# A change to a kernel

A Trainium2 kernel in Tile. Each change is traced through the code before it is run; then its result is given, and at the end why.

## The inputs

The reference program's inputs, by name, type and shape:

~~~text
x: float32 [8, 64, 64, 96]
L0_conv_in_proj_w: float32 [384, 96]
L0_conv_conv_w: float32 [192, 1, 3, 3]
L0_conv_conv_b: float32 [192]
L0_conv_x_proj_w: float32 [4, 38, 192]
L0_conv_dt_projs_w: float32 [4, 192, 6]
L0_conv_dt_projs_b: float32 [4, 192]
L0_conv_A_logs: float32 [768, 16]
L0_conv_Ds: float32 [768]
L0_conv_norm_g: float32 [192]
L0_conv_norm_b: float32 [192]
L0_conv_out_proj_w: float32 [96, 192]
L1_conv_in_proj_w: float32 [96, 384]
L1_conv_conv_w: float32 [192, 1, 3, 3]
L1_conv_conv_b: float32 [192]
L1_conv_x_proj_w: float32 [192, 38]
L1_conv_dt_proj_w: float32 [6, 192]
L1_conv_dt_proj_b: float32 [192]
L1_conv_A_log: float32 [192, 16]
L1_conv_D_skip: float32 [192]
L1_conv_out_proj_w: float32 [192, 96]
L1_conv_ln_g: float32 [192]
L1_conv_ln_b: float32 [192]
~~~

## The kernel

This version passes the check below. Parts that the changes do not touch are left out, as marked.

~~~python
import math
from contextlib import ExitStack, contextmanager
import concourse.bass as bass
import concourse.tile as tile
from concourse import mybir
from concourse._compat import with_exitstack
F32 = mybir.dt.float32
AF = mybir.ActivationFunctionType
ALU = mybir.AluOpType
PSUM = bass.MemoryType.PSUM
LATE = "in0", "in1", "cw0", "cw1", "cb0", "cb1", "spread", "pick"
NB, HH, WW, C = 8, 64, 64, 96
L = HH * WW
NH = 2
D = NH * C
N, R, K = 16, 6, 4
T = 1024
NT = L // T
MM = 512
SUB = T // MM
P = 128
Q = 4
GC = 32
GS = P // GC
# ... lines 25 to 31 stand in the diff
SETS = 4
AHEAD_BC = 4
PER = NG * NS
HEAD = 160
HN = K * HEAD
HEADS = HEAD, 40, 24, 16
OFFSETS = [2 * sum(HEADS[:i]) for i in range(len(HEADS))]
BLOCK = 2 * sum(HEADS)
HT = 2 * BLOCK
# ... lines 41 to 44 left out
def two_ss2d_layers(ctx: ExitStack, tc: tile.TileContext, t: dict, out: bass.AP):
    nc = tc.nc
    const = ctx.enter_context(tc.tile_pool(name="const", bufs=1))
    keep = ctx.enter_context(tc.tile_pool(name="keep", bufs=1))
    dram = ctx.enter_context(tc.tile_pool(name="dram", bufs=1, space=bass.MemoryType.DRAM))
    small = ctx.enter_context(tc.tile_pool(name="small", bufs=2))
    psum = psum_y = None
    @contextmanager
    def rotating(sums=2):
        nonlocal psum, psum_y
        with (
            tc.tile_pool(name="psum", bufs=2, space=PSUM) as psum,
            tc.tile_pool(name="psum_y", bufs=sums, space=PSUM) as psum_y,
# ... lines 58 to 93 left out
    for l in range(2):
        taps.append(const.tile([C + 1, NH, 9, C], F32, name=f"taps{l}"))
        nc.gpsimd.memset(taps[l][C:], 0.0)
        with tc.tile_pool(name="setup", bufs=1) as pool:
# ... lines 98 to 131 left out
            nc.tensor.matmul(got[name][:C, 0:1], w["group"], src, start=True, stop=True)
# ... lines 133 to 137 left out
        def tiny(out, src, func=AF.Identity, **more):
# ... lines 139 to 161 left out
        stages, got = group_norm_stages(st, bank)
        nc.scalar.preload_act_table_set("natural_log_exp_and_others")
        for stage in stages:
# ... lines 165 to 168 left out
    def padded(pool, name, first=True, rows=HH + 2):
# ... lines 170 to 193 left out
        def by_pe(r):
            ps = bank("ps_cv")
            for tap in range(9):
                nc.tensor.matmul(
                    ps[:C, :],
                    w[f"tap{l}"][:, tap, :],
                    tap_of(xn, r, step, tap),
                    start=tap == 0,
                    stop=tap == 8,
                )
            bias = w[f"cb{l}"][:, 0:1]
            at = slice(r * WW, (r + step) * WW)
            nc.scalar.activation(xc[:, 0, at], ps[:C, :], AF.Silu, bias=bias)
# ... lines 207 to 259 left out
        rows = T // WW
# ... lines 261 to 276 left out
        rows = T // WW
        at = xn[:, 1 + i * rows : 1 + (i + 1) * rows, 1 : 1 + WW]
        src = grid(x1T[:, i * T : (i + 1) * T])
        nc.vector.tensor_scalar(at, src, norm[0], norm[1], ALU.subtract, ALU.mult)
    def conv_second(x1T, st, xc, staged=None):
        with (
            tc.tile_pool(name="conv", bufs=1) as pool,
            tc.tile_pool(name="pmm", bufs=4, space=PSUM) as pmm,
            tc.tile_pool(name="ptap", bufs=1, space=PSUM) as ptap,
        ):
            bank = lambda name: pmm.tile([P, MM], F32, tag="mm", name=name)
# ... lines 288 to 303 left out
    def local(ap, by_column, start, n):
        if not by_column:
            return ap[:, start : start + n]
        cols = ap.rearrange("p (a b) -> p b a", b=T // HH)
        return cols[:, start // HH : (start + n) // HH, :]
# ... lines 309 to 311 left out
        far, far_col = xc_far[b]
        nc.sync.dma_start(far[:, h, at], v)
        rows = slice(at.start // WW, at.stop // WW)
# ... lines 315 to 320 left out
        t0 = unit["t0"]
        unit["u"] = upool.tile([C, NH, T], F32, name="u")
        src = xc_far[b][unit["column"]]
        nc.sync.dma_start(unit["u"], src[:, :, t0 : t0 + T])
    def skip_term(unit, h, y):
        t0 = unit["t0"]
        nc.scalar.mul(y[:, h, t0 : t0 + T], unit["u"][:, h, :], w["dsum0"][:, h : h + 1])
    def like(ap, by_column):
        return ap.rearrange("p (a b) -> p a b", b=HH) if by_column else ap
    def scan_parts(b):
        units, jobs, sets = [], [], []
        for k in range(K):
            order = range(NT) if k < 2 else range(NT - 1, -1, -1)
            for nth, i in enumerate(order):
# ... lines 335 to 337 left out
                for h in range(NH):
                    jobs.append(dict(unit=unit, h=h))
                    for g in range(NG):
                        group = dict(unit=unit, job=jobs[-1], h=h, g=g)
                        sets += [
                            dict(unit=unit, group=group, i=i, first=h == g == i == 0)
                            for i in range(NS)
                        ]
        if b >= 1:
            unit, more_jobs, more = short_parts(b - 1)
            units, jobs, sets = units + [unit], jobs + more_jobs, sets + more
        x_dbl = [dram.tile([2 * ROWS, L], F32, name=f"x_dbl{c}", bufs=2) for c in "rc"]
        return units, jobs, sets, x_dbl
    def short_parts(b):
        unit = dict(short=True, nth=None, n=HT, b=b)
        jobs, sets = [], []
        for h in range(NH):
            jobs.append(dict(unit=unit, h=h))
            for g in range(NG):
                group = dict(unit=unit, job=jobs[-1], h=h, g=g)
                sets.append(dict(unit=unit, group=group, i=0, first=False))
        return unit, jobs, sets
    def scan_rows(b, y, parts, plan, rows, beside):
# ... lines 361 to 366 stand in the diff
            tc.tile_pool(name="pacc", bufs=1, space=PSUM) as pacc,
            tc.tile_pool(name="pmisc", bufs=1, space=PSUM) as pmisc,
        ):
            units, jobs, sets, x_dbl = parts
            total = len(sets)
# ... lines 372 to 378 stand in the diff
                for n in range(-AHEAD, max(total + 4, max(plan, default=0) + 1)):
                    at = lambda i: sets[n + i] if 0 <= n + i < total else None
                    m, j = divmod(n + 1, PER)
                    if j == 0 and 0 <= m < len(jobs):
                        stages = []
                        if m + 2 < len(jobs):
                            prepare = short_ready if jobs[m + 2]["unit"]["short"] else ready_by_time
                            stages += prepare(x_dbl, jobs[m + 2], arena, pmisc)
                            unit = jobs[m + 2]["unit"]
                            if not unit["short"] and unit["k"] == 0:
                                h = jobs[m + 2]["h"]
                                stages.append((14, lambda u=unit, h=h: skip_term(u, h, y)))
                        if m // NH + 2 < len(units):
                            unit = units[m // NH + 2]
                            if m % NH == 0 and not unit["short"]:
                                stages.append((6, lambda u=unit: load_u(b, u)))
# ... lines 395 to 413 stand in the diff
                    read_out(at(-1), work)
                    early(at(2), work)
                    late = (n + 1) % NS == 0
                    if not late:
                        collect(at(-3), y, pacc)
                    for stage in plan.pop(n, []):
                        stage()
                    if late:
# ... lines 422 to 425 left out
    def place(i, k):
        start = k // 2 * BLOCK + OFFSETS[i] + k % 2 * HEADS[i]
        return slice(start, start + HEADS[i])
    def head_of(i, k):
        return slice(0, HEADS[i]) if k < 2 else slice(HEAD - HEADS[i], HEAD)
    def extend(ap):
        pairs = ap.rearrange("p (d a) -> p d a", d=2)
        for i in range(1, NS):
            for d in range(2):
                src = pairs[:, d, : 2 * HEAD].rearrange("p (k a) -> p k a", a=HEAD)
                dst = blocks(ap, i)[:, d, :].rearrange("p (k a) -> p k a", a=HEADS[i])
                nc.scalar.copy(dst, src[:, :, head_of(i, 2 * d)])
    def load_channels(rep, src):
        for s in range(GS):
            nc.sync.dma_start(rep[GC * s : GC * (s + 1)], src)
    def load_states(rep, src):
        for s in range(GS):
# ... lines 443 to 457 stand in the diff
    def replicate(s, x_dbl, loads):
        if s and s["group"]["h"] == 0 and s["group"]["g"] == 0 and not s["unit"]["short"]:
# ... lines 460 to 466 stand in the diff
    def replicate_short(s, c, loads):
        if s and s["unit"]["short"] and s["group"]["h"] == 0 and s["group"]["g"] == 0:
            unit = s["unit"]
            rep = loads.tile([P, T], F32, tag="bc_rep", name=f"{c}_rep", bufs=ring(s))
            unit[c, 0] = rep[:, :HT]
            at = R if c == "b" else R + N
# ... lines 473 to 478 stand in the diff
        src = x_dbl[k % 2][k // 2 * ROWS :, t0 : t0 + T]
        nc.sync.dma_start(unit["x_dbl"][: R + 1, :], src[: R + 1, :])
    def projection(x_dbl, unit, piece, pmisc):
        k, t0, col = unit["k"], unit["t0"], unit["column"]
        kept = x_dbl[k % 2]
        def product(s):
            at = slice(s * MM, (s + 1) * MM)
            unit["ps"] = pmisc.tile([P, MM], F32, tag="mm", name="ps_proj0")
            for hh in range(NH):
                nc.tensor.matmul(
                    unit["ps"][: 2 * ROWS, :],
                    w["wx0"][:, k % 2, hh, :],
                    local(unit["u"][:, hh, :], col, s * MM, MM),
# ... lines 492 to 494 left out
        def take(s):
            if s == 0:
                unit["x_dbl"] = piece.tile([2 * ROWS, T], F32, name="x_dbl0")
            nc.scalar.activation(
                unit["x_dbl"][:, s * MM : (s + 1) * MM],
                unit["ps"][: 2 * ROWS, :],
                AF.Identity,
                bias=w["one_rows"],
            )
            if s == SUB - 1:
                nc.sync.dma_start(kept[:, t0 : t0 + T], unit["x_dbl"])
        if k >= 2:
            return [(6, lambda: low_rows(x_dbl, unit, piece))]
        return [
            (2, lambda: product(0)),
            (3, lambda: take(0)),
            (3, lambda: product(1)),
            (4, lambda: take(1)),
# ... lines 513 to 528 stand in the diff
        halves = [slice(s * MM, (s + 1) * MM) for s in range(SUB)]
        def argument(s):
            job["ps"] = pmisc.tile([P, MM], F32, tag="mm", name="ps_dt0")
            nc.tensor.matmul(
                job["ps"][:C, :],
                w["dtw0"][:, k, h * C : (h + 1) * C],
                unit["x_dbl"][: R + 1, halves[s]],
                start=True,
                stop=True,
            )
        def parts(s):
            if s == 0:
                job["dt"] = piece.tile([C, T], F32, name="dt0")
                job["z"] = piece.tile([C, T], F32, name="z0")
            nc.scalar.activation(job["dt"][:, halves[s]], job["ps"][:C, :], AF.Relu)
            nc.scalar.activation(job["z"][:, halves[s]], job["ps"][:C, :], AF.Abs)
        def exponential():
            nc.scalar.activation(job["z"], job["z"], AF.Exp, scale=-1.0)
        def logarithm():
            job["ln"] = piece.tile([C, T], F32, name="ln0")
            nc.scalar.activation(job["ln"], job["z"], AF.Ln, bias=1.0)
        def rounded():
            job["dtu"] = piece.tile([C, T], F32, name="dtu0")
            nc.scalar.activation(job["dtu"], job["z"], AF.Identity, bias=1.0)
        def rounding():
            nc.scalar.activation(job["dtu"], job["dtu"], AF.Identity, bias=1.0, scale=-1.0)
        def sums():
            z, ln = job["z"], job["ln"]
            nc.vector.tensor_tensor(z, z, job["dtu"], ALU.add)
            nc.vector.tensor_tensor(ln, ln, z, ALU.add)
            nc.vector.tensor_tensor(ln, ln, job["dt"], ALU.add)
            job["dt"] = ln
        return [
            (0, lambda: argument(0)),
            (1, lambda: parts(0)),
            (1, lambda: argument(1)),
            (2, lambda: parts(1)),
            (3, exponential),
            (4, rounded),
            (5, rounding),
            (6, logarithm),
            (10, sums),
            (13, lambda: take_product(job)),
            (15, lambda: store_deltas(job)),
        ]
    def ready_by_time(x_dbl, job, arena, pmisc):
        unit, h = job["unit"], job["h"]
# ... lines 576 to 581 left out
        def argument(s):
            ps = pmisc.tile([P, MM], F32, tag="mm", name="ps_dt0")
            job["ps"] = ps[:, : BLOCKS * C].rearrange("p (j c) -> p j c", c=C)
            for j in range(BLOCKS):
                at = (s * BLOCKS + j) * P
                nc.tensor.matmul(
                    job["ps"][:, j, :],
                    unit["x_dbl"][: R + 1, at : at + P],
                    w["dtw0"][:, k, h * C : (h + 1) * C],
                    start=True,
                    stop=True,
                )
        def parts(s):
            if s == 0:
                job["z"], job["relu"] = term(0), term(1)
            nc.scalar.activation(of(s, "relu"), job["ps"], AF.Relu)
            nc.scalar.activation(of(s, "z"), job["ps"], AF.Abs)
        def exponential():
            nc.scalar.activation(job["z"], job["z"], AF.Exp, scale=-1.0)
        def rounded():
            job["e"] = term(2)
            nc.scalar.activation(job["e"], job["z"], AF.Identity, bias=1.0)
        def rounding():
            nc.scalar.activation(job["e"], job["e"], AF.Identity, bias=1.0, scale=-1.0)
        def logarithm():
# ... lines 607 to 610 left out
        def total(s):
            job["ps"] = pmisc.tile([P, MM], F32, tag="mm", name="ps_sp0")
            for j in range(BLOCKS):
                for i, name in enumerate(("z", "e", "ln", "relu")):
                    nc.tensor.matmul(
                        job["ps"][:C, j * P : (j + 1) * P],
                        job[name][:, s * BLOCKS + j, :],
                        w["whole_eye"],
                        is_transpose=True,
                        start=i == 0,
                        stop=i == 3,
# ... lines 622 to 647 stand in the diff
        def product(s):
            unit["ps"] = pmisc.tile([P, MM], F32, tag="mm", name="ps_short")
            at = halves[s]
            for hh in range(NH):
                nc.tensor.matmul(
                    unit["ps"][: R + 2 * N, : at.stop - at.start],
# ... lines 654 to 658 left out
        def take(s):
            if s == 0:
                unit["x_dbl"] = piece.tile([2 * ROWS, T], F32, name="x_dbl0")
            at, m = halves[s], R + 2 * N
            nc.scalar.copy(unit["x_dbl"][:m, at], unit["ps"][:m, : at.stop - at.start])
            if s == 1:
                unit["far"] = dram.tile([m, HT], F32, name="x_dbl1_short", bufs=2)
                nc.sync.dma_start(unit["far"], unit["x_dbl"][:m, :HT])
# ... lines 667 to 672 left out
    def short_ready(x_dbl, job, arena, pmisc):
        unit, h = job["unit"], job["h"]
        halves = [slice(d * BLOCK, (d + 1) * BLOCK) for d in range(2)]
        def bank(s, name):
            job["ps"] = pmisc.tile([P, MM], F32, tag="mm", name=name)
# ... lines 678 to 681 left out
        def argument(s):
            job["v"] = bank(s, "ps_dt1")
            lhs = w["dtw1"][:, 0, h * C : (h + 1) * C]
            nc.tensor.matmul(job["v"], lhs, unit["x_dbl"][:R, halves[s]], start=True, stop=True)
        def parts(s):
            if s == 0:
                job["dt"], job["z"] = tile_of("dt0"), tile_of("z0")
            bias = w["dtb1"][:, 0, h : h + 1]
            nc.scalar.activation(job["dt"][:, halves[s]], job["v"], AF.Relu, bias=bias)
            nc.scalar.activation(job["z"][:, halves[s]], job["v"], AF.Abs, bias=bias)
# ... lines 692 to 694 left out
            job["dtu"] = tile_of("dtu0")
# ... lines 696 to 703 left out
        def total(s):
            job["v"] = bank(s, "ps_sp1")
            for i, term in enumerate(("z", "dtu", "ln", "dt")):
                nc.tensor.matmul(
                    job["v"],
                    w["eye"],
                    job[term][:, halves[s]],
                    start=i == 0,
                    stop=i == 3,
                )
        def delta(s):
            nc.scalar.copy(job["ln"][:, halves[s]], job["v"])
        def product():
            nc.gpsimd.tensor_tensor(job["dtu"], job["ln"], xs[unit["b"]][:, h, :], ALU.mult)
# ... lines 718 to 723 left out
                job["cum"] = tile_of("dt0")
# ... lines 725 to 728 left out
        def lowest():
            extend(job["cum"])
            last = small.tile([C, NS * K], F32, name="last_short")
            for i in range(NS):
                for d in range(2):
# ... lines 734 to 737 left out
                    nc.scalar.activation(
# ... lines 739 to 741 left out
                        scale=w["least1"][:, h, i : i + 1],
# ... lines 743 to 746 left out
        def store():
# ... lines 748 to 752 left out
            for c in ("dt", "dtu", "cum"):
                job[f"{c}_far"] = dram.tile([C, HT], F32, name=f"{c}_short", bufs=3)
                nc.sync.dma_start(job[f"{c}_far"], job[c])
        return [
            (1, lambda: argument(0)),
            (2, lambda: parts(0)),
            (2, lambda: argument(1)),
            (3, lambda: parts(1)),
            (3, exponential),
            (4, logarithm),
            (4, rounded),
            (5, rounding),
            (6, lambda: total(0)),
            (7, lambda: delta(0)),
            (7, lambda: total(1)),
            (8, lambda: delta(1)),
            (8, lambda: running(1)),
            (8, lambda: again(0)),
            (9, product),
            (9, lambda: running(0)),
            (10, lowest),
            (11, store),
# ... lines 775 to 784 stand in the diff
            for i in range(NS):
                rate = w["a1"][:, column(s) + i :][:, :1]
                src = blocks(s["group"]["dt"], i)
                nc.scalar.activation(blocks(s["decay"], i), src, AF.Exp, scale=rate)
            return
        rate = s["unit"]["k"] * (D // GC * NS) + column(s)
        rate = w["a0"][:, rate : rate + 1]
        nc.scalar.activation(s["decay"], s["group"]["dt"], AF.Exp, scale=rate)
    def gate(s):
        if s and s["unit"]["short"]:
            for i in range(NS):
                rate = w["a1_half"][:, column(s) + i :][:, :1]
                cum = blocks(s["group"]["cum"], i)
                nc.scalar.activation(cum, cum, AF.Tanh, bias=half_log, scale=rate)
    def drive(s, short, pdrive):
        if s and s["i"] == 0 and s["unit"]["short"] == short:
            s["group"]["drive"] = pdrive.tile([P, T], F32, name="drive")[:, : s["unit"]["n"]]
            nc.scalar.copy(s["group"]["drive"], s["group"]["dtu"])
    def early(s, work):
        if s and by_gpsimd(s):
            s["buf"] = work.tile([P, T], F32, name="set", bufs=SETS)[:, : s["unit"]["n"]]
            b = s["unit"]["b", s["i"]]
            nc.gpsimd.tensor_tensor(s["buf"], s["group"]["dtu"], b, ALU.mult)
# ... lines 808 to 818 stand in the diff
                buf, s["group"]["cum"], 1.0, buf, ALU.add, ALU.mult
            )
            for d in (slice(0, BLOCK), slice(HT - 1, BLOCK - 1, -1)):
                nc.vector.tensor_tensor_scan(
                    buf[:, d], s["decay"][:, d], buf[:, d], 0.0, ALU.mult, ALU.add
                )
            return
        s["last"] = state[:, column(s) : column(s) + 1]
# ... lines 827 to 833 stand in the diff
        )
    def keep_state(s):
        if s and not s["unit"]["short"] and s["unit"]["nth"] < NT - 1:
            nc.scalar.copy(s["last"], s["buf"][:, edge(s["unit"])])
    def read_out(s, work):
        if s:
            s["out"] = work.tile([P, T], F32, name="out", bufs=4)[:, : s["unit"]["n"]]
            nc.gpsimd.tensor_tensor(s["out"], s["buf"], s["unit"]["c", s["i"]], ALU.mult)
    def collect(s, y, pacc):
        if not s:
            return
        unit, group = s["unit"], s["group"]
        h, g = group["h"], group["g"]
        if s["i"] == 0:
            group["acc"] = pacc.tile([P, MM], F32, name="acc0")
        if unit["short"]:
            for k in range(K):
                for i in range(NS):
                    nc.tensor.matmul(
                        group["acc"][GC * k : GC * (k + 1), head_of(i, k)],
# ... lines 854 to 857 left out
                        skip_group_check=True,
# ... lines 859 to 861 left out
        parts = [(group["acc"][GC * a : GC * (a + 1), :n], a * n) for a in range(Q)]
# ... lines 863 to 872 left out
        for acc, at in parts:
# ... lines 874 to 884 left out
        unit, h, g = s["unit"], s["group"]["h"], s["group"]["g"]
# ... lines 886 to 902 left out
    def conv_beside(plan, pmisc, pool, edged, l, src, far, norm, starts, ends=None):
        rows = MM // WW
# ... lines 905 to 922 left out
                job["ps"] = pmisc.tile([P, MM], F32, tag="mm", name="ps_conv")
# ... lines 924 to 939 left out
        def store(job, c, h):
# ... lines 941 to 951 left out
            full, part = divmod(HEAD, HH)
            at = slice(c * rows, (c + 1) * rows)
            dst = segment(1)[:, : full * HH].rearrange("p (a b) -> p a b", b=HH)
            nc.scalar.copy(dst[:, :, at], by_col[:, :full, :])
            dst = segment(3)[:, part:].rearrange("p (a b) -> p a b", b=HH)
# ... lines 957 to 962 left out
        for c in range(L // MM):
            put(max(starts[2 * c][0] - 8, -1), load, c)
            put(max(starts[2 * c][0] - 4, 1), normalize, c)
            for h in range(NH):
                job = {}
                step, counts, wait = starts[2 * c + h]
                first = 0
                for n in counts:
                    put(step, products, job, c, h, first, n)
                    first += n
                    step += 1
                assert first == 9
                put(step, curve, job)
                put(step + wait, product, job)
                put(step + wait + 1, store, job, c, h)
        if ends is not None:
            for h in range(NH):
                put(step + wait + 2 + h, extend, ends[:, h, :])
    def windows(first, n, b):
        found = []
# ... lines 983 to 997 stand in the diff
            plan = {}
            edged = pool.tile([C + 1, MM // WW + 2, WW + 2], F32, name="edged")
            nc.gpsimd.memset(edged[:C], 0.0)
            nc.gpsimd.memset(edged[C:], 1.0)
            if b >= 1:
                xc1_far[b - 1] = dram.tile([C, NH, L], F32, name="xc1_far", bufs=2)
                xs[b - 1] = pool.tile([C, NH, HT], F32, name="x_short")
                conv_beside(
                    plan, pmisc, pool, edged, 1, x1[b - 1], xc1_far[b - 1], norm1[b - 1],
                    windows(0, 16, b), xs[b - 1],
                )
            if b + 1 < NB:
                far_maps(b + 1)
                conv_beside(
                    plan, pmisc, pool, edged, 0, t["x"][b + 1], b + 1, norm0[b + 1],
# ... lines 1013 to 1016 left out
    def states_rep(x_dbl, n, piece):
        far = dram.tile(list(x_dbl.shape), F32, name="x_dbl1_far")
        nc.sync.dma_start(far, x_dbl)
        reps = []
        for c, at in (("b", R), ("c", R + N)):
            reps.append(piece.tile([P, NS, n], F32, name=f"{c}_rep1"))
# ... lines 1023 to 1025 left out
    def segments(ap):
        by_col = ap.rearrange("p (a b) -> p b a", b=WW)
        full, part = divmod(HEAD, HH)
# ... lines 1029 to 1036 left out
    def scan_last(b, xc):
        unit, jobs, sets = short_parts(b)
        unit["ring"] = 4
        with (
            tc.tile_pool(name="piece", bufs=1) as piece,
            tc.tile_pool(name="loads", bufs=2) as loads,
            tc.tile_pool(name="work", bufs=2) as work,
        ):
            xs[b] = piece.tile([C, NH, HT], F32, name="x_short")
            for h in range(NH):
                for k, at, src in segments(xc[:, h, :]):
                    dst = xs[b][:, h, place(0, k)][:, at]
                    nc.vector.tensor_copy(shaped(dst, src), src)
                extend(xs[b][:, h, :])
            with tc.tile_pool(name="pmisc", bufs=4, space=PSUM) as pmisc:
                for _, stage in short_projection(None, unit, piece, pmisc):
                    stage()
                arena = piece.tile([P, 4 * T], F32, name="arena")
                for job in jobs:
                    for _, stage in short_ready(None, job, arena, pmisc):
                        stage()
                for h in range(NH):
                    for i in range(NT):
                        at = xc[:, h, i * T : (i + 1) * T]
                        nc.vector.tensor_scalar(
                            at, at, w["dsum1"][:, h : h + 1], None, ALU.mult
                        )
            with (
                tc.tile_pool(name="pslot", bufs=2, space=PSUM) as pslot,
                tc.tile_pool(name="pdrive", bufs=1, space=PSUM) as pdrive,
                tc.tile_pool(name="pacc", bufs=2, space=PSUM) as pacc,
                tc.manual_schedule(),
            ):
# ... lines 1070 to 1079 stand in the diff
                    collect(at(-2), xc, pacc)
                    add_sums(at(-3), xc)
    def add_sums(s, y):
        if not s:
            return
        h, g = s["group"]["h"], s["group"]["g"]
        for k, at, dst in segments(y[GC * g : GC * (g + 1), h, :]):
            part = shaped(s["group"]["acc"][GC * k : GC * (k + 1), at], dst)
            nc.vector.scalar_tensor_tensor(dst, part, 0.5, dst, ALU.mult, ALU.add)
    def scan_phase(l, xc, y):
        with tc.tile_pool(name="piece", bufs=1) as piece, tc.tile_pool(
            name="work", bufs=NS
        ) as work:
            load_late(piece, "spread")
            jobs = []
            for k in range(K):
                order = range(NT) if k < 2 else range(NT - 1, -1, -1)
                for nth, i in enumerate(order):
                    for h in range(NH):
                        jobs.append(dict(k=k, nth=nth, t0=i * T, h=h))
# ... lines 1100 to 1107 left out
    def prepare(l, xc, jobs, n, states, piece):
        job = jobs[n]
        k, nth, t0, h = job["k"], job["nth"], job["t0"], job["h"]
        first, last = nth == 0, nth == NT - 1
# ... lines 1112 to 1116 left out
                states["cum"] = piece.tile([C, NH], F32, name="cstate")
# ... lines 1118 to 1120 left out
            ps = psum.tile([P, T], F32, tag="ps", name="ps_proj")
# ... lines 1122 to 1130 left out
            x_dbl = piece.tile([m, T], F32, name="x_dbl", bufs=1)
# ... lines 1132 to 1136 left out
        ps = psum.tile([P, T], F32, tag="ps", name="ps_dt")
# ... lines 1138 to 1147 left out
        dtu = piece.tile([C, T], F32, name="dtu")
# ... lines 1149 to 1153 left out
        nc.scalar.activation(z, z, AF.Exp, scale=-1.0)
# ... lines 1155 to 1157 left out
        nc.scalar.activation(z, ln, AF.Exp, scale=-1.0)
# ... lines 1159 to 1169 left out
            cum = piece.tile([C, T], F32, name="cum")
# ... lines 1171 to 1182 left out
    def ordered(ap, job):
        return ap[:, ::-1] if job["backward"] else ap
# ... lines 1185 to 1187 left out
        rep = psum.tile([P, T], F32, tag="ps", name="ps_rep")
# ... lines 1189 to 1198 left out
        col = (job["h"] * NG + g) * NS
        rates = [w[f"a{l}"][:, job["kw"] * (D // GC * NS) + col + i :][:, :1] for i in range(NS)]
        decay, hidden = ([work.tile([P, T], F32, name=x) for _ in range(NS)] for x in "dh")
        rep = spread(job["dt"], g)
        for i in range(NS):
            nc.scalar.activation(decay[i], rep, AF.Exp, scale=rates[i])
        rep = spread(job["cum"], g)
        for i in range(NS):
            nc.scalar.activation(hidden[i], rep, AF.Sigmoid, bias=log_eps, scale=rates[i])
        rep = spread(job["dtu"], g)
# ... lines 1209 to 1234 left out
    def out_phase(*streams, plan=None, brief=None):
        with (
            tc.tile_pool(name="final", bufs=1) as pool,
            tc.tile_pool(name="pmm", bufs=2, space=PSUM) as pmm,
            tc.tile_pool(name="pvar", bufs=2, space=PSUM) as pvar,
            tc.tile_pool(name="pz", bufs=2, space=PSUM) as pz,
            tc.tile_pool(name="prow", bufs=1, space=PSUM) as prow,
# ... lines 1242 to 1266 left out
                ps = pmm.tile([P, MM], F32, tag="mm", name="ps_zb")
# ... lines 1268 to 1293 left out
                    ps = pz.tile([P, MM], F32, name="ps_z")
# ... lines 1295 to 1382 left out
    def finish_second(norm, y, chunk, dst):
        def done(i, ps, x):
            nc.vector.tensor_tensor(x, ps, x, ALU.add)
            return lambda: nc.scalar.dma_start(dst[:, i * MM : (i + 1) * MM], x)
# ... lines 1387 to 1395 left out
    def first_norm(b, bank):
        st = stats_tile()
        with tc.tile_pool(name="stats", bufs=2) as pool:
            for i in range(L // MM):
                piece = pool.tile([C, MM], F32, name="x_st")
                nc.sync.dma_start(piece, t["x"][b][:, i * MM : (i + 1) * MM])
                chunk_stats(st, i, piece)
        return group_norm(st, bank)
    def first_deltas(b, load, pool, bank):
# ... lines 1405 to 1412 stand in the diff
        with tc.tile_pool(name="pfirst", bufs=2, space=PSUM) as pfirst:
            bank = lambda name: pfirst.tile([P, MM], F32, tag="mm", name=name)
            with tc.tile_pool(name="map0", bufs=1, side="right") as pool0:
                xc = pool0.tile([C, NH, L], F32, name="xc0")
                with tc.tile_pool(name="first", bufs=1) as pool:
                    norm0[0] = conv_first(t["x"][0], xc, pool, bank)
                def load(unit):
                    unit["u"] = upool.tile([C, NH, T], F32, name="u")
                    t0 = unit["t0"]
                    nc.sync.dma_start(unit["u"], xc[:, :, t0 : t0 + T])
                with tc.tile_pool(name="before", bufs=1) as pool:
                    parts, stages = first_deltas(0, load, pool, pfirst)
                    for stage in stages:
                        stage()
                    far_maps(0)
                    for h in range(NH):
                        for i in range(NT):
                            at = slice(i * T, (i + 1) * T)
# ... lines 1431 to 1440 left out
    def short_sum(b, pool, brief, put):
        y1 = pool.tile([C, NH, L], F32, tag="map", name="y1")
        ys = brief.tile([C, NH, HN], F32, name="ys")
        rows = T // WW
        full, part = divmod(HEAD, HH)
# ... lines 1446 to 1472 left out
        def load_sums(h, g):
            dst = ys[GC * g : GC * (g + 1), h, :].rearrange("c (k a) -> c k a", a=HEAD)
# ... lines 1475 to 1488 left out
    def planner():
        plan = {}
        def put(step, stage, *args):
            plan.setdefault(step, []).append(lambda: stage(*args))
        return plan, put
    def between(b, y):
        st = stats_tile()
        with (
            tc.tile_pool(name="before", bufs=1, side="right") as before,
            tc.tile_pool(name="xs", bufs=1) as xpool,
            tc.tile_pool(name="behind", bufs=1) as pool,
        ):
            plan, put = planner()
            streams = [finish_first(b, y, st, xpool)]
            if b >= 1:
                streams.append(second_of(b - 1, pool, before, xpool, put))
            found = {}
            def beside(pmm):
# ... lines 1507 to 1514 stand in the diff
                put(24, nc.scalar.preload_act_table_set, "natural_log_exp_and_others")
                for step, stage in zip((17, 18, 19, 20, 21, 24), stages, strict=True):
                    put(step, stage)
                if b + 2 < NB:
                    ahead = stats_tile()
                    pieces = []
                    def piece(i):
                        pieces.append(before.tile([C, MM], F32, name="x_st", bufs=3))
# ... lines 1523 to 1526 left out
                    stages, found[0] = group_norm_stages(ahead, bank)
                    for step, stage in zip((13, 14, 15, 16, 17, 18), stages, strict=True):
                        put(step, stage)
                return plan
            out_phase(*streams, plan=beside, brief=before)
            for kind, norm, image in ((1, norm1, b), (0, norm0, b + 2)):
                if kind in found:
                    norm[image] = tuple(found[kind][x] for x in ("gm", "r", "shift"))
        return found["parts"]
    def finish(b, y):
        st = stats_tile()
        found = {}
        with tc.tile_pool(name="x1T", bufs=1, side="right") as pool1:
            x1T = pool1.tile([C, L], F32, name="x1T")
            with (
                tc.tile_pool(name="maps", bufs=1) as maps,
                tc.tile_pool(name="last", bufs=1, side="right") as last,
            ):
                late_conv(1, last)
                xn = padded(last, "xn1")
                with tc.tile_pool(name="behind", bufs=1) as pool:
# ... lines 1548 to 1558 left out
                        bank = lambda name: pmm.tile([P, MM], F32, tag="mm", name=name)
# ... lines 1560 to 1572 left out
    def general_second(b):
        with tc.tile_pool(name="x1T", bufs=1) as pool1:
# ... lines 1575 to 1583 left out
            for h in range(NH):
                nc.vector.tensor_scalar(
                    y[:, h, :], xc[:, h, :], w["dsum1"][:, h : h + 1], None, ALU.mult
# ... lines 1587 to 1590 left out
    w["least1"] = const.tile([C, NH, NS], F32, name="least1")
    with tc.tile_pool(name="setup", bufs=1) as pool:
        rates = pool.tile([C, NH, N], F32, name="rates")
        nc.sync.dma_start(rates, t["a1_rows"])
        nc.scalar.activation(rates, rates, AF.Exp)
        by_set = rates.rearrange("p h (i s) -> p h i s", s=GS)
        nc.vector.tensor_reduce(w["least1"], by_set, mybir.AxisListType.X, ALU.min)
    worst = const.tile([C, 1], F32, name="worst")
# ... lines 1599 to 1604 stand in the diff
            for b in range(NB):
                y = keep.tile([C, NH, L], F32, name="map")
                with (
                    tc.tile_pool(name="rows", bufs=1) as rows,
                    tc.tile_pool(name="beside", bufs=1) as pool,
                ):
                    scan_rows(b, y, parts, beside(b, pool), rows, pool)
                if b + 1 < NB:
                    parts = between(b, y)
    finish(NB - 1, y)
    with rotating():
        ps = psum.tile([P, T], F32, tag="ps", name="ps_flag")
        nc.tensor.matmul(ps[:1, :C], worst, w["eye"], start=True, stop=True)
# ... lines 1618 to 1694 left out
~~~

## The check

Each version is built for the chip and then run in the instruction-level simulator with its race detector on. The run must end, and the outputs must be finite and agree with the reference within bounds. A version can fail by a data race, a semaphore race, a deadlock, NaN or inf, wrong values, a read of memory that it has not written, or a refusal by the build. The simulator fills memory that was never written with NaN and refuses most reads of bytes that still belong to an earlier tile. Tile gives a tile its slot at its first write; tiles of one tag take their slots in the order in which the code first writes them, while other ready work may be reordered; a deadlock over slots is found when the kernel is built.

## Change 1, to the kernel above

~~~diff
--- before.py
+++ after.py
@@ -25,7 +25,12 @@
 NG = C // GC
 NS = N // GS
 BLOCKS = MM // P
-HALF = 2 * (T // P) * C
+HALF = T // 2
+RB = P // 2
+NR = HALF // RB
+PARTS = 4
+BY_PE = 1
+RING = 2 * NS
 ROWS = R + 1 + 2 * N
 PE_ROWS = 40
 AHEAD = 5
@@ -361,6 +366,7 @@
         with (
             tc.tile_pool(name="loads", bufs=2, side="right") as loads,
             tc.tile_pool(name="piece", bufs=1) as piece,
+            tc.tile_pool(name="diagonals", bufs=1) as diagonals,
             tc.tile_pool(name="work", bufs=2) as work,
             tc.tile_pool(name="pslot", bufs=2, space=PSUM) as pslot,
             tc.tile_pool(name="pdrive", bufs=1, space=PSUM) as pdrive,
@@ -372,7 +378,7 @@
             plan = plan(pmisc)
             with tc.manual_schedule():
                 state = None
-                arena = piece.tile([P, 4 * T], F32, name="arena")
+                arena = piece.tile([P, 5 * T], F32, name="arena")
                 plan.setdefault(-1, []).insert(0, lambda: low_rows(x_dbl, units[1], rows))
                 for h in range(NH):
                     plan.setdefault(h, []).append(lambda h=h: skip_term(units[0], h, y))
@@ -395,19 +401,29 @@
                             if m % NH == 1:
                                 project = short_projection if unit["short"] else projection
                                 stages += project(x_dbl, unit, rows, pmisc)
+                        if m + 1 < len(jobs) and m > 0 and not jobs[m + 1]["unit"]["short"]:
+                            first = 8 + m % NH if m + 2 < K * NT * NH or len(jobs) == K * NT * NH else 4
+                            steps = (first, first + 1, first + 1, first + 2)
+                            stages += zip(steps, turning(jobs[m + 1], pmisc))
                         for step, stage in stages:
                             plan.setdefault(n + step, []).append(stage)
-                    fetch(at(AHEAD), False, loads)
-                    fetch(at(2), True, loads)
+                    fetch(at(AHEAD), ("dt",), False, loads)
+                    fetch(at(AHEAD - 1), ("dtu",), False, loads)
+                    fetch(at(2), ("dt", "dtu", "cum"), True, loads)
                     replicate(at(AHEAD_BC), x_dbl, loads)
+                    spread_diagonal(at(2 * PER), x_dbl)
+                    head = sets[0] if n == -AHEAD else at(2 * NS - 1)
+                    load_diagonal(head, range(1), diagonals)
+                    load_diagonal(at(NS - 1), range(1, PARTS), diagonals)
                     replicate_short(at(AHEAD_BC), "b", loads)
                     replicate_short(at(AHEAD_BC - 1), "c", loads)
                     if at(0) and at(0)["unit"]["nth"] == 0 and at(0)["first"]:
                         state = piece.tile([P, D // GC * NS], F32, name="state0", bufs=2)
                     advance_set(at(0), state, work)
                     keep_state(at(-1))
-                    fill(at(1), pslot)
-                    drive(at(2), False, pdrive)
+                    product_by_pe(at(1), pslot)
+                    fill(at(1), pslot, work)
+                    drive(at(1), False, pdrive)
                     drive(at(1), True, pdrive)
                     release(at(-4), y, beside)
                     gate(at(1))
@@ -443,15 +459,15 @@
             part = src[s : s + 1].broadcast_to([GC, *src.shape[1:]])
             nc.sync.dma_start(rep[GC * s : GC * (s + 1)], part)
     def ring(s):
-        return s["unit"].get("ring", 2 * NS + 1)
-    def fetch(s, short, loads):
+        return s["unit"].get("ring", RING)
+    def fetch(s, names, short, loads):
         if s and s["i"] == 0 and s["unit"]["short"] == short:
             group, n = s["group"], s["unit"]["n"]
-            for c in ("dt", "dtu", "cum") if short else ("dt", "dtu"):
-                if c == "cum":
-                    rep = loads.tile([P, T], F32, tag="bc_rep", name="cum_rep", bufs=ring(s))
+            for c in names:
+                if short and c != "dt":
+                    rep = loads.tile([P, T], F32, tag="bc_rep", name=f"{c}_rep", bufs=ring(s))
                 else:
-                    rep = loads.tile([P, T], F32, name=f"{c}_rep")
+                    rep = loads.tile([P, T], F32, name=f"{c}_rep", bufs=2 if c == "dt" else 1)
                 group[c] = rep[:, :n]
                 src = group["job"][f"{c}_far"][GC * group["g"] :, :][:GC, :]
                 load_channels(group[c], src)
@@ -460,7 +476,9 @@
             unit = s["unit"]
             rows = x_dbl[unit["k"] % 2][unit["k"] // 2 * ROWS :, unit["t0"] : unit["t0"] + T]
             for c, at in (("b", R + 1), ("c", R + 1 + N)):
-                rep = loads.tile([P, T], F32, tag="bc_rep", name=f"{c}_rep", bufs=2 * NS + 1)
+                if c == "b" and by_pe(s):
+                    continue
+                rep = loads.tile([P, T], F32, tag="bc_rep", name=f"{c}_rep", bufs=RING)
                 src = rows[at + GS * s["i"] :, :][:GS, :]
                 load_states(rep, src)
                 unit[c, s["i"]] = rep
@@ -473,6 +491,66 @@
             for i in range(NS):
                 src = blocks(unit["far"][at + GS * i :, :][:GS, :], i)
                 load_states(blocks(unit[c, 0], i), src)
+    def spread_diagonal(s, x_dbl):
+        if not s or s["unit"]["short"] or not s["first"]:
+            return
+        unit = s["unit"]
+        far = unit["diagonal"] = diagonal_far[(unit["k"] * NT + unit["nth"]) % 2]
+        whole = far[:]
+        dst = bass.AP(
+            tensor=whole.tensor,
+            offset=whole.offset,
+            ap=[[NR * GS * RB + 1, RB], [GS * RB, NR], [RB, GS], [P // 2 * NR * GS * RB, 2]],
+        )
+        row = unit["k"] // 2 * ROWS + R + 1 + GS * BY_PE
+        src = x_dbl[unit["k"] % 2][row : row + GS, unit["t0"] : unit["t0"] + T]
+        nc.sync.dma_start(dst, src.rearrange("s (h b r) -> r b s h", h=2, b=NR))
+    def load_diagonal(s, parts, diagonals):
+        if not s or s["unit"]["short"] or not s["first"]:
+            return
+        n = NR // PARTS
+        for i in parts:
+            part = diagonals.tile([P, n, GS, RB], F32, name="diagonal", bufs=PARTS + 1)
+            nc.sync.dma_start(part, s["unit"]["diagonal"][:, i * n : (i + 1) * n])
+            s["unit"]["diagonal", i] = part
+    def product_by_pe(s, pslot):
+        if not s or not by_pe(s):
+            return
+        group, n = s["group"], NR // PARTS
+        s["drive"] = pslot.tile([P, T], F32, name="decay")
+        turned, at = group["job"]["turned"], slice(GC * group["g"], GC * (group["g"] + 1))
+        for b in range(NR):
+            for i in range(GS):
+                for h in range(2):
+                    rows = slice(RB * h, RB * (h + 1))
+                    start = HALF * h + RB * b
+                    nc.tensor.matmul(
+                        s["drive"][GC * i : GC * (i + 1), start : start + RB],
+                        turned[rows, b, at],
+                        s["unit"]["diagonal", b // n][rows, b % n, i, :],
+                        start=True,
+                        stop=True,
+                        skip_group_check=True,
+                    )
+    def turning(job, pmisc):
+        def turn(s):
+            if s == 0:
+                job["turned"] = upool.tile([P, NR, C], F32, name="turned")
+            ps = pmisc.tile([P, MM], F32, tag="mm", name="ps_turn")
+            job["v"] = ps[:, : NR // 2 * C].rearrange("p (b c) -> p b c", c=C)
+            src = job["dtu"].rearrange("c (b q) -> c b q", b=NR)
+            for b in range(NR // 2):
+                nc.tensor.matmul(
+                    job["v"][:, b, :],
+                    src[:, s * (NR // 2) + b, :],
+                    w["eye"],
+                    is_transpose=True,
+                    start=True,
+                    stop=True,
+                )
+        def take(s):
+            nc.scalar.copy(job["turned"][:, s * (NR // 2) : (s + 1) * (NR // 2), :], job["v"])
+        return [lambda: turn(0), lambda: take(0), lambda: turn(1), lambda: take(1)]
     def low_rows(x_dbl, unit, piece):
         k, t0 = unit["k"], unit["t0"]
         unit["x_dbl"] = piece.tile([2 * ROWS, T], F32, name="x_dbl0")
@@ -513,16 +591,23 @@
         ]
     def take_product(job):
         col = job["unit"]["column"]
-        nc.gpsimd.tensor_tensor(
-            like(job["dtu"], col),
-            like(job["dt"], col),
-            local(job["unit"]["u"][:, job["h"], :], col, 0, T),
-            ALU.mult,
-        )
+        u = local(job["unit"]["u"][:, job["h"], :], col, 0, T)
+        if col:
+            u = u.rearrange("c (h b) r -> c h b r", h=2)
+        else:
+            u = in_turn(u)
+        nc.gpsimd.tensor_tensor(turned_view(job["dtu"]), in_turn(job["dt"]), u, ALU.mult)
+    def in_turn(ap):
+        return ap.rearrange("c (h b r) -> c h b r", h=2, b=NR)
+    def turned_view(ap):
+        return ap.rearrange("c (b h r) -> c h b r", h=2, b=NR)
     def store_deltas(job):
         for c in ("dt", "dtu"):
-            job[f"{c}_far"] = dram.tile([C, T], F32, name=f"{c}_far", bufs=3)
-            nc.sync.dma_start(job[f"{c}_far"], job[c])
+            far = job[f"{c}_far"] = dram.tile([C, T], F32, name=f"{c}_far", bufs=3)
+            if c == "dt":
+                nc.sync.dma_start(far, job[c])
+            else:
+                nc.sync.dma_start(in_turn(far), turned_view(job[c]))
     def ready_first(x_dbl, job, piece, pmisc):
         unit, h = job["unit"], job["h"]
         k, t0, col = unit["k"], unit["t0"], unit["column"]
@@ -622,26 +707,27 @@
                     )
         def delta(s):
             if s == 0:
-                job["dt"] = arena[:C, 3 * T :]
+                job["dt"] = arena[:C, 3 * T : 4 * T]
             nc.scalar.copy(job["dt"][:, s * MM : (s + 1) * MM], job["ps"][:C, :])
         def product():
-            job["dtu"] = arena[:C, HALF : HALF + T]
+            job["dtu"] = arena[:C, 4 * T :]
             take_product(job)
+        late, last = 1 - h, unit["k"] == K - 1 and unit["nth"] == NT - 1 and h == NH - 1
         return [
-            (0, lambda: argument(0)),
-            (1, lambda: parts(0)),
-            (1, lambda: argument(1)),
-            (2, lambda: parts(1)),
-            (3, exponential),
-            (5, rounded),
-            (6, rounding),
-            (7 if h == 0 else 6, logarithm),
-            (10, lambda: total(0)),
-            (11, lambda: delta(0)),
-            (11, lambda: total(1)),
-            (12, lambda: delta(1)),
-            (13, product),
-            (14, lambda: store_deltas(job)),
+            (late, lambda: argument(0)),
+            (1 + late, lambda: parts(0)),
+            (1 + late, lambda: argument(1)),
+            (2 + late, lambda: parts(1)),
+            (3 + late, exponential),
+            (4 + late, rounded),
+            (5 + late, rounding),
+            (6 + late, logarithm),
+            (11 - late, lambda: total(0)),
+            (12 - late, lambda: delta(0)),
+            (12 - late, lambda: total(1)),
+            (13 - late, lambda: delta(1)),
+            (14 - late, product),
+            (15 - late - last, lambda: store_deltas(job)),
         ]
     def short_projection(x_dbl, unit, piece, pmisc):
         halves = [slice(d * BLOCK, (d + 1) * BLOCK) for d in range(2)]
@@ -775,10 +861,18 @@
         ]
     def column(s):
         return (s["group"]["h"] * NG + s["group"]["g"]) * NS + s["i"]
+    def by_pe(s):
+        return s["i"] == BY_PE and not s["unit"]["short"]
     def by_gpsimd(s):
-        return s["i"] == NS - 1
-    def fill(s, pslot):
+        return s["i"] == 0 and s["group"]["g"] != 1 and not s["unit"]["short"]
+    def fill(s, pslot, work):
         if not s:
+            return
+        if by_pe(s):
+            s["decay"] = work.tile([P, T], F32, name="decay_far", bufs=1)
+            rate = s["unit"]["k"] * (D // GC * NS) + column(s)
+            rate = w["a0"][:, rate : rate + 1]
+            nc.scalar.activation(s["decay"], s["group"]["dt"], AF.Exp, scale=rate)
             return
         s["decay"] = pslot.tile([P, T], F32, name="decay")[:, : s["unit"]["n"]]
         if s["unit"]["short"]:
@@ -808,11 +902,15 @@
     def advance_set(s, state, work):
         if not s:
             return
-        unit = s["unit"]
+        unit, source = s["unit"], s.get("buf")
         if not by_gpsimd(s):
             s["buf"] = work.tile([P, T], F32, name="set", bufs=SETS)[:, : unit["n"]]
-            b = unit["b", s["i"]]
-            nc.vector.tensor_tensor(s["buf"], s["group"]["drive"], b, ALU.mult)
+            if by_pe(s):
+                source = s["drive"]
+            else:
+                b = unit["b", s["i"]]
+                nc.vector.tensor_tensor(s["buf"], s["group"]["drive"], b, ALU.mult)
+                source = s["buf"]
         if unit["short"]:
             buf = s["buf"]
             nc.vector.scalar_tensor_tensor(
@@ -827,7 +925,7 @@
         nc.vector.tensor_tensor_scan(
             ordered(s["buf"], unit),
             ordered(s["decay"], unit),
-            ordered(s["buf"], unit),
+            ordered(source, unit),
             0.0 if unit["nth"] == 0 else s["last"],
             ALU.mult,
             ALU.add,
@@ -983,15 +1081,11 @@
         last = K * NT * NH - (0 if b >= 1 else NH)
         for m in range(first, first + n):
             at = m * PER - 1
-            unit = m // NH + 2
-            projects = m % NH == 1 and (unit < K // 2 * NT or b >= 1 and unit == K * NT)
             assert m < last
             if b >= 1 and m + NH >= K * NT * NH:
                 found.append((at + 10, (3, 3, 3), 1))
-            elif projects:
-                found.append((at + 5, (3, 3, 3), 1))
             else:
-                found.append((at + 3, (3, 2, 2, 2), 2))
+                found.append((at + 3 + m % NH, (3, 3, 3), 1))
         return found
     def beside(b, pool):
         def make(pmisc):
@@ -1070,10 +1164,10 @@
                 for n in range(-4, len(sets) + 4):
                     at = lambda i: sets[n + i] if 0 <= n + i < len(sets) else None
                     replicate_short(at(AHEAD_BC), "b", loads)
-                    fetch(at(2), True, loads)
+                    fetch(at(2), ("dt", "dtu", "cum"), True, loads)
                     replicate_short(at(AHEAD_BC - 1), "c", loads)
                     advance_set(at(0), None, work)
-                    fill(at(1), pslot)
+                    fill(at(1), pslot, None)
                     drive(at(1), True, pdrive)
                     gate(at(1))
                     read_out(at(-1), work)
@@ -1405,8 +1499,10 @@
         units, jobs, sets, x_dbl = parts = scan_parts(b)
         stages = [(0, lambda i=i: load(units[i])) for i in range(2)]
         stages += projection(x_dbl, units[0], pool, bank)
+        stages.append((0, lambda: spread_diagonal(sets[0], x_dbl)))
         for job in jobs[:NH]:
             stages += ready_first(x_dbl, job, pool, bank)
+            stages += [(0, stage) for stage in turning(job, bank)]
         stages += projection(x_dbl, units[1], pool, bank)
         return parts, [stage for _, stage in stages]
     def begin():
@@ -1507,8 +1603,10 @@
                 bank = lambda name: pmm.tile([P, MM], F32, tag="mm", name=name)
                 load = lambda unit: load_u(b + 1, unit)
                 found["parts"], stages = first_deltas(b + 1, load, before, pmm)
-                steps = (0, 0) + (1, 2, 2, 3) + (4, 5, 5, 6, 6, 7, 7, 6, 8, 9, 9)
-                steps += (8, 9, 9, 10, 10, 11, 12, 14, 15, 16, 16) + (11, 12, 12, 13)
+                steps = (0, 0) + (1, 2, 2, 3) + (4,) + (4, 5, 5, 6, 6, 7, 7, 6, 8, 9, 9)
+                steps += (22, 23, 23, 24)
+                steps += (8, 9, 9, 10, 10, 11, 12, 14, 15, 16, 16) + (24, 25, 25, 26)
+                steps += (11, 12, 12, 13)
                 for step, stage in zip(steps, stages, strict=True):
                     put(step, stage)
                 stages, found[1] = group_norm_stages(st, bank)
@@ -1599,6 +1697,12 @@
     nc.vector.memset(worst, 2.0 * GONE)
     x1 = dram.tile([NB, C, L], F32, name="x1")
     xc_far, xc1_far, ys_far, xs, norm0, norm1 = ({} for _ in range(6))
+    diagonal_far = [dram.tile([P, NR, GS, RB], F32, name=f"diagonal{i}") for i in range(2)]
+    with tc.tile_pool(name="setup", bufs=1) as pool:
+        zero = pool.tile([P, NR, GS, RB], F32, name="zero")
+        nc.gpsimd.memset(zero, 0.0)
+        for far in diagonal_far:
+            nc.sync.dma_start(far, zero)
     with tc.tile_pool(name="u", bufs=2) as upool:
         parts = begin()
         with tc.manual_schedule():
~~~

### Trace

1. Hunks in order.
 - Constants: HALF=512, RB=64, NR=8, PARTS=4, BY_PE=1, RING=8.
 - `scan_rows`: new pool `diagonals`; arena 4T to 5T; `turning` planned; `fetch` split by name; `drive` moved to at(1); `product_by_pe` before `fill`.
 - Loads: `bc_rep` ring 9 to 8; `dtu` rep bufs 2 to 1; no B rep for the PE set.
 - New functions: `spread_diagonal`, `load_diagonal`, `product_by_pe`, `turning` (tags "diagonal", "decay", "turned", "mm").
 - `take_product`/`store_deltas`: dtu held in (b h r) order.
 - `ready_by_time`: dtu in arena 4T..5T; steps moved.
 - `by_gpsimd`, `fill`, `advance_set`: sources change.
 - `windows`: steps; `scan_last`: arguments.
 - `first_deltas` and `between`: spread and turning stages and a new `steps` tuple.
 - DRAM `diagonal_far`, zeroed through a setup tile.

2. Does the diagonal land where the product reads it? The destination offset is r*(2048+1) + b*256 + s*64 + h*64*2048, so element (h*64+r, b, s, r). The source index is t = 512h+64b+r. The off-diagonal bytes come from the `zero` DMA and later spreads touch only the diagonal. Each element is named once, so the values are right.

3. Does the transposed dtu agree? `turned_view` puts t=(h,b,r) at column 128b+64h+r. `turn` transposes block b, `src[:, b, :]` of [96,128], into `job["v"][:, b, :]` of [128,96]; four blocks take 384 fp32, inside one 2 KiB bank. Partition 64h+r of `turned` thus holds t=512h+64b+r, matching the diagonal. `store_deltas` writes DRAM back in time order through `in_turn(far)`, so the other sets read ordinary dtu.

4. Do the product's matmuls collide in PSUM? Operands are [64,32] and [64,64], fp32, output at partitions 0/32/64/96. For h=0 the columns are 0..511 and for h=1 512..1023, so rows 0-63 write only the first bank of the slot and rows 64-127 only the second. The Trainium skill's PSUM page warns of different row tiles writing one bank; `start = HALF * h + RB * b` keeps them in separate banks. Each product is a single matmul with start, so cleared bits cost nothing.

5. `s["drive"]` on "decay" with bufs=2: set n+1 takes a slot at trip n, the slot of set n-1, whose scan was issued a trip before. `decay_far` with one buffer is written at trip n and scanned at n+1; the next PE set comes four later. The VectorE scan takes its drive from PSUM and its decay from SBUF, so only one tensor input is in PSUM; for other sets the scan's source is SBUF `buf` and decay alone is in PSUM. Legal.

6. Steady-state `turning`: job m starts at n=12m-1. Job m+1 turns at steps 8..11, so n=12m+7..12m+10; its first PE product is at n=12m+12. Job m-1, the earlier owner of that of two `turned` slots, ended its products at n=12m-4. The arena dtu of job m+2 is written at step 13 or 14, after n=12m+11, past the last turn. This closes on those numbers. Whether left-out lines 576-581 use HALF cannot be seen.

7. Diagonal loads: five slots of 2 KiB, four used per unit, part 0 loaded seven sets ahead and the rest three ahead. The spread is 24 sets ahead onto one of two DRAM images. The extra slot carries part 0 while the old unit still reads parts 1 to 3; its next parts 1..3 come at trip base-3, after the old unit's last PE product (set base-3, issued at trip base-4). Closed.

8. `first_deltas` in `begin`: the order is ready_first(job 0), turning(job 0), ready_first(job 1), turning(job 1). `job["dtu"] = piece.tile([C, T], F32, name="dtu0")` has one slot, as the pool "before" has bufs=1. Job 0's last reader, turn(1), is traced before job 1's `rounded` writes the slot. No conflict here.

9. Does `between` keep that order? Zipping: loads 0,0; projection 1,2,2,3; spread 4; job 0's eleven stages 4,5,5,6,6,7,7,6,8,9,9; job 0's turning 22,23,23,24; job 1's eleven 8,9,9,10,10,11,12,14,15,16,16; job 1's turning 24,25,25,26; projection 11,12,12,13. The count is 2+4+1+11+4+11+4+4=41, matching the stages, so strict zip passes.

10. Now the slot of "dtu0", pool `before`, bufs=1. Job 0: `rounded` (sixth stage) at step 7 is the first write, `take_product` at 9 writes the product, `store_deltas` at 9 reads it, and turn(0) at 22 and turn(1) at 23 read it again through `job["dtu"].rearrange(...)`. Job 1: `rounded` is its sixth stage, step 11, and creates the second "dtu0" tile with a ScalarE write. Before the change job 0's last reader was the store at step 9, so step 11 was free. Now the slot cannot be released until the PE transposes of steps 22 and 23.

11. Can the turn run earlier and break the circle? The loop over images, with `between`, stands inside `with tc.manual_schedule():` after `begin()`, so the order is the code's order. ScalarE stops at job 1's `rounded`, waiting for a release that follows job 0's turn. PE reaches that turn only after the work of steps 11 to 21, and turn(1) at 23 follows `take(0)`, a ScalarE copy that stands behind the stopped `rounded` in ScalarE's queue. The Trainium skill's PSUM page states that the ScalarE queue is strict FIFO. Hence rounded(job 1) waits for turn(1) of job 0; that turn stands behind take(0) only if it needs its bank or its place: `ps_turn` rotates over pmm's two banks of tag "mm", and the second turn's bank may be free.

12. Correction to step 11's last link: two banks could hold both turns, so take(0) is not needed for the circle. The remaining links are in `out_phase`, partly left out: its `ps_zb` tiles share tag "mm" in the same two-bank pool, and the projection stage `take(0)` at step 12 is a ScalarE read of a "mm" bank written at step 11. That read stands behind `rounded`, its bank stays held, and so does the one of `product(1)` at 12 with `take(1)` at 13. Both banks are then held, and turn(0) at 22 needs a third in tag order. The circle closes on printed lines.

13. Is a second dtu0 slot hidden somewhere? `ready_first` is printed from its head through `rounded`, and the call passes `before`, declared bufs=1. The "dtu0" tile gives no `bufs=` of its own, so it has the pool's one slot. No second slot exists.

14. Remaining: `scan_last` passes None as `work`, but `fill` uses it only for PE sets, which exclude short units. SBUF growth is about 16 KiB; the total cannot be formed.

15. Weighing: mapping, banks and steady-state slots hold. The one-slot "dtu0" tile in `between` is claimed at step 11 while job 0's tile is still to be read at 22 and 23, on every schedule that keeps the code's order. The forecast is a slot deadlock, found at the build.

Verdict before the run: it deadlocks (chance of passing: 10 in 100).

### Result

The version deadlocked.

~~~text
DeadlockException: Deadlock detected!
Tile dtu0_16995 (needed by I-16996, InstActivation from kernel.py::637) is waiting for a slot of tag 'dtu0' (without tag= or offset=, a tile's tag is its name) of pool 'before' (bufs=1); all of that tag's slots are held by dtu0_16873.
Tile ps_z_17031 (needed by I-17032, InstMatmult from kernel.py::1390) is waiting for a slot of tag 'ps_z' (without tag= or offset=, a tile's tag is its name) of pool 'pz' (bufs=2); all of that tag's slots are held by ps_z_17005, ps_z_17007.
If the tiles on a line above must be live at the same time, raise bufs= for their tag or give some of them another tag.
  line 1794, in kernel: with tile.TileContext(nc) as tc:
~~~

## Trying a fix

Step 10 found it: `dtu0_16995` is job 1's `rounded` at step 11; `dtu0_16873`, holding the only slot of `before`, is job 0's tile, still unread by its turns at 22 and 23. Tracing both turns before `rounded` frees it without a second tile.

~~~diff
--- before.py
+++ after.py
@@ -1605,6 +1605,6 @@
                 found["parts"], stages = first_deltas(b + 1, load, before, pmm)
                 steps = (0, 0) + (1, 2, 2, 3) + (4,) + (4, 5, 5, 6, 6, 7, 7, 6, 8, 9, 9)
-                steps += (22, 23, 23, 24)
-                steps += (8, 9, 9, 10, 10, 11, 12, 14, 15, 16, 16) + (24, 25, 25, 26)
+                steps += (10, 11, 11, 11)
+                steps += (8, 9, 9, 9, 10, 11, 12, 14, 15, 16, 16) + (24, 25, 25, 26)
                 steps += (11, 12, 12, 13)
                 for step, stage in zip(steps, stages, strict=True):
~~~

Job 0's product and store stay at 9; its turns come at 10 and 11 and are put before job 1's `rounded` at 11. Job 1's `parts(1)` moves to 9, so its bank is read before `turn(0)`, and `take(1)` precedes the projection's product at 11. The 41 stages still match. Risks are the left-out `ps_zb` timing, whether steps 25 and 26 are run, and the short units of later images, which the deadlock hid. Chance of passing: 68 in 100.

The patched version was refused by the build.

~~~text
ValueError: Unable to balance aps with more than 3 dims for APs diagonal0_173 and x_dblr_482 with shapes [64, 32, 2, 1, 1] and [64, 8, 4, 2, 1]; aps [[2049, 64], [64, 32], [131072, 2], [1, 1], [1, 1]] and [[1, 64], [64, 8], [4096, 4], [512, 2], [1, 1]]
  Generated at kernel.py:507
  line 1794, in kernel: with tile.TileContext(nc) as tc:
~~~

### A second try, on top of the first

The first fault is gone: no deadlock over `dtu0` is reported, and a refusal that it hid now shows. The message names `spread_diagonal`'s DMA from `x_dblr_482` to `diagonal0_173`. On the destination, `b` (256, 8) and `s` (64, 4) merge into [64, 32], beside r at 2049 and h at 131072. The source keeps 64, 8, 4 and 2 at strides 1, 64, 4096 and 512, so balancing needs four dimensions, plus one element. The change's single four-way copy set it off. One copy per `h` and `s` leaves r, b and the element. `store_deltas` has the same shape of risk: dtu's SBUF side is c, h, b, r, four dimensions, so it is split by `h` as well. Layouts and values stay as they were.

~~~diff
--- before.py
+++ after.py
@@ -498,12 +498,15 @@
         far = unit["diagonal"] = diagonal_far[(unit["k"] * NT + unit["nth"]) % 2]
         whole = far[:]
-        dst = bass.AP(
-            tensor=whole.tensor,
-            offset=whole.offset,
-            ap=[[NR * GS * RB + 1, RB], [GS * RB, NR], [RB, GS], [P // 2 * NR * GS * RB, 2]],
-        )
         row = unit["k"] // 2 * ROWS + R + 1 + GS * BY_PE
         src = x_dbl[unit["k"] % 2][row : row + GS, unit["t0"] : unit["t0"] + T]
-        nc.sync.dma_start(dst, src.rearrange("s (h b r) -> r b s h", h=2, b=NR))
+        src = src.rearrange("s (h b r) -> h s r b", h=2, b=NR)
+        for h in range(2):
+            for i in range(GS):
+                dst = bass.AP(
+                    tensor=whole.tensor,
+                    offset=whole.offset + h * RB * NR * GS * RB + i * RB,
+                    ap=[[NR * GS * RB + 1, RB], [GS * RB, NR]],
+                )
+                nc.sync.dma_start(dst, src[h, i, :, :])
     def load_diagonal(s, parts, diagonals):
         if not s or s["unit"]["short"] or not s["first"]:
@@ -608,5 +611,7 @@
                 nc.sync.dma_start(far, job[c])
             else:
-                nc.sync.dma_start(in_turn(far), turned_view(job[c]))
+                for h in range(2):
+                    dst = in_turn(far)[:, h, :, :]
+                    nc.sync.dma_start(dst, turned_view(job[c])[:, h, :, :])
     def ready_first(x_dbl, job, piece, pmisc):
         unit, h = job["unit"], job["h"]
~~~

Each spread copy now has 64 by 8 single elements, three dimensions with the element, and each dtu store has 96 by 8 by 64. Offsets h*131072 + i*64 reproduce the old addresses, and the eight copies name disjoint elements. The new risk is the larger number of DMAs, whose ordering before `load_diagonal` rests on tracking of the hand-built pattern. Races or wrong values could show only in the simulation, which no version has reached yet. Chance of passing: 60 in 100.

The patched version passed the check.

The pass confirms the earlier turns and the split copies together; it was not run on a chip. The patch cures both faults and keeps the change. It gives up the late turning of job 0; a second `dtu0` slot was another place to mend. No run tested the `store_deltas` split alone. "which no version has reached yet" is false: the kernel above passed the check, simulation included.

## Why change 1 failed

The rule is that a slot frees only after its tile's last access, here job 0's last reader, and inside a manual schedule each engine that it orders keeps the code's order. Before the change, job 0's last use was `store_deltas` at step 9, ahead of job 1's `rounded` at 11. The second rule comes from the refusal: both sides of a DMA must balance within the builder's limit on dimensions. Before the change `spread_diagonal` did not exist.

On a chip. The build stops while the instructions are being ordered, so no program exists and nothing reaches a chip.

The trace in hindsight. The verdict of a deadlock was right. Step 10 decided it; steps 9 and 13 support it.

Step 12: "Both banks are then held, and turn(0) at 22 needs a third" names the wrong PE stop. The message shows a matmul waiting for ps_z_17031, tag 'ps_z' of pool 'pz', with both slots held. Its "The circle closes on printed lines" is also false: the lines that write and read `ps_z` are left out, so how that wait hangs on `rounded` cannot be seen.

Step 7: "the old unit still reads parts 1 to 3" leaves out part 0: every product reads parts 0 to 3, so the old four plus the new part 0 fill the five slots.

Step 2 checked the addresses of the spread, but not whether its copy could be built; the second run refused it. Step 14 left the SBUF total open; the patched version's pass shows that it fits.

To carry over. When a change adds a late reader to a tile under a manual schedule, compare that reader's planned step with the step of the first write that reuses its slot, which with one slot is the next first write under the same tag. A reader planned after that write deadlocks if it waits, through any engine's order, for work that stands behind the write. For a new DMA, also count the dimensions that remain on each side after merging.
